# A change to a kernel

A Trainium2 kernel in raw Bass. Each change is traced through the code before it is run; then its result is given, and at the end why.

## The inputs

From the reference program:

~~~python
kernel_name = 'mk_flamingo_gated_d2_seqx_r4_d0dbe0'
~~~

The reference program's inputs, by name, type and shape:

~~~text
x: float32 [4, 512, 512]
ctx_512: float32 [4, 512, 128]
g_xattn: float32 [2]
g_ffn: float32 [2]
L0_ffn_w_gate: float32 [512, 8]
L0_ffn_w_gate_up: float32 [8, 512, 512]
L0_ffn_w_down: float32 [8, 256, 512]
L0_ffn_w_sh_gate_up: float32 [512, 2048]
L0_ffn_w_sh_down: float32 [1024, 512]
L1_ffn_gate_w: float32 [512, 32]
L1_ffn_wg: float32 [32, 512, 192]
L1_ffn_wu: float32 [32, 512, 192]
L1_ffn_wd: float32 [32, 192, 512]
L1_ffn_sg: float32 [512, 384]
L1_ffn_su: float32 [512, 384]
L1_ffn_sd: float32 [384, 512]
~~~

## The kernel

This version passes the check below. Parts that the changes do not touch are left out, as marked.

~~~python
from contextlib import ExitStack
import concourse.bass as bass
from concourse import mybir
ALU = mybir.AluOpType
ACT = mybir.ActivationFunctionType
AX = mybir.AxisListType
F32 = mybir.dt.float32
F32R = mybir.dt.float32r
I32 = mybir.dt.int32
P = 128
B, S, H = 4, 512, 512
TOK = B * S
TT = TOK // P
TPB = S // P
QH, KVH = 32, 8
D = H // QH
G = QH // KVH
KVD = KVH * D
EPS = 1e-5
UNITS = B * KVH
# ... lines 21 to 34 left out
RING_ORDER = [entry for k in range(KVH) for entry in ring_order(k)]
RING_BANK = {entry: i % 3 for i, entry in enumerate(RING_ORDER)}
RING_BANK[RING_ORDER[-1]] = 1
def make_attention(nc, layer, t):
    x = t["x"]
    with ExitStack() as ctx:
        def sb(name, shape, dt=F32):
            return ctx.enter_context(nc.sbuf_tensor(f"{name}_{layer}", shape, dt))
        def sem(name):
            return t["sem"]("attn_" + name)
        score_ps = ctx.enter_context(nc.psum_tensor(f"score_ps_{layer}", [P, 2, 2, S], F32))
        ring_ps = ctx.enter_context(nc.psum_tensor(f"ring_ps_{layer}", [P, 3, S], F32))
        out_ps = ctx.enter_context(nc.psum_tensor(f"out_ps_{layer}", [P, S], F32))
        xh = sb("xh", [P, TPB, 2, KVH, PAIR])
        ctx_tok = sb("ctx_tok", [P, TT, KVD])
        ctx_T = sb("ctx_T", [P, 2, TOK])
        k_hi, k_lo = sb("k_hi", [P, 2, TOK], F32R), sb("k_lo", [P, 2, TOK], F32R)
        v_ones = sb("v_ones", [P, RING, TPB, 32])
        stats, mean_var, rstd, minus_half = t["stats"], t["mean_var"], t["rstd"], t["minus_half"]
        gate_raw = sb("gate_raw", [P, 2])
        gate = t["gates"]
        q_raw = sb("q_raw", [P, 2, S])
        q_hi, q_lo = sb("q_hi", [P, 2, 2, S], F32R), sb("q_lo", [P, 2, 2, S], F32R)
        no_max = sb("no_max", [P // 4, 2, S])
        q_turned = sb("q_turned", [P, RING, 2, S], F32R)
        k_turned = sb("k_turned", [P, RING, S], F32R)
        maxima = sb("maxima", [P, 2, TPB, G])
        max_parts = sb("max_parts", [P, 2, TPB, 2 * G], F32R)
        max_rows = sb("max_rows", [2 * G, 2, S], F32R)
        probs = sb("probs", [P, 2, 2, 2, S])
# ... lines 65 to 76 stand in the diff
        max_placed = [sem("max_placed_even"), sem("max_placed_odd")]
# ... lines 78 to 87 stand in the diff
                step(B, k)
        def stage(b, k, lag):
            if isinstance(b, int) and not 0 <= b * KVH + k - lag < UNITS:
                return None
            return b * KVH + (k - lag)
        def batch_head(b, k, lag):
            return b + (k - lag) // KVH, (k - lag) % KVH
        def past(b, k, n):
            return not isinstance(b, int) or b * KVH + k >= n
        def turn_of(b, k):
            if k % 2 == 0 or (isinstance(b, int) and b == B):
                return None
            return b * (KVH // 2) + (k + 3) // 2
        def max_place(b, k, i):
            lag, n = LAG_MAX - (i + AHEAD) // SLOTS, (i + AHEAD) % SLOTS
            return lag, n, stage(b, k, lag)
        def ring(k, what, i=0):
            return ring_ps[:, RING_BANK[k, what, i], :]
# ... lines 106 to 126 stand in the diff
                    sp.nop(nofuse=True)
                if past(b, k, 2):
                    sp.wait_ge(placed[k % 2], b * (16 * PLACES * KVH // 2) + 16 * PLACES * (k // 2))
                    sp.nop(nofuse=True)
                half, rows = k // 4, slice((k % 4) * PAIR, (k % 4 + 1) * PAIR)
                for part, src in ((0, k_hi), (1, k_lo), (2, k_hi)):
# ... lines 133 to 139 stand in the diff
                                 ).then_inc(placed[k % 2], 16)
            def place_max(b, k):
                if (u := stage(b, k, LAG_NEG)) is None:
# ... lines 143 to 146 left out
                    sp.dma_start(q_turned[3 + 4 * part:P:64, slot, :, :].bitcast(F32),
                                 max_rows[part * G:(part + 1) * G, par, :].bitcast(F32)).then_inc(max_placed[par], 16)
            def step(b, k):
# ... lines 150 to 156 stand in the diff
            pool.memset(no_max[:], 0.0).then_inc(filled, 1)
            pool.memset(k_turned[:].bitcast(F32), -1.0).then_inc(filled, 1)
            pool.memset(v_ones[:], 0.0).then_inc(pool_set, 1)
# ... lines 160 to 162 left out
            def root(b, n=0):
                tiles = slice(b * TPB, (b + 1) * TPB)
                pool.wait_ge(ln_var, n + b + 1)
                pool.tensor_tensor(out=rstd[:, tiles], in0=mean_var[:, tiles, 1], in1=minus_half[:, tiles], op=ALU.pow
                                   ).then_inc(ln_rstd, 1)
            def put_v(b, k):
# ... lines 169 to 171 left out
                if past(b, k, LAG_MAX + RING):
                    pool.wait_ge(pv_done, TPB * u + (TPB - TPB * RING))
                    pool.nop(nofuse=True)
                pool.tensor_copy(v_ones[:, (k - LAG_MAX) % RING, :, 0:D], ctx_tok[:, bass.ds(bb * TPB, TPB), g * D:(g + 1) * D]
                                 ).then_inc(v_ready, 1)
            def split_max(b, k):
# ... lines 178 to 181 left out
                if past(b, k, LAG_NEG + 2):
                    pool.wait_ge(max_turned, u + (-1))
                pool.nop(nofuse=True)
                pool.tensor_copy(max_parts[:, par, :, 0:G], maxima[:, par, :, :]).then_inc(max_hi, 1)
                pool.wait_ge(max_hi, u + 1)
                pool.nop(nofuse=True)
                pool.tensor_tensor(out=max_parts[:, par, :, G:2 * G], in0=maxima[:, par, :, :],
                                   in1=max_parts[:, par, :, 0:G].bitcast(F32), op=ALU.subtract).then_inc(max_split, 1)
            def split_q(b, k):
                if (turn := turn_of(b, k)) is None:
                    return
                pair, half = (k + 3) // 2 % 2, (k + 3) // 4 % 2
                pool.wait_ge(q_copied, turn + 1)
                if past(b, k, 5):
                    for par in range(2):
                        pool.wait_ge(placed[par], b * (16 * PLACES * KVH // 2) + 32 * PLACES * ((k + 3) // 4 - 1))
# ... lines 198 to 204 stand in the diff
            def add_x(b, k):
                if (u := stage(b, k, LAG_OUT)) is None:
                    return
                bb, g = batch_head(b, k, LAG_OUT)
                xu = x[:, bass.ds(bb * TPB, TPB), g * (G * D):(g + 1) * (G * D)]
                pool.wait_ge(out_read, u + 1)
                pool.nop(nofuse=True)
                pool.tensor_tensor(out=xu, in0=xu, in1=scaled[:].rearrange("p (c h) d -> p c (h d)", c=TPB), op=ALU.add
# ... lines 213 to 225 stand in the diff
                put_v(b, k)
                split_q(b, k)
# ... lines 228 to 234 stand in the diff
            def ring_bank_free(b, k, what, i=0):
                at = RING_ORDER.index((k, what, i))
                for back in range(1, len(RING_ORDER)):
                    k0, what, i = RING_ORDER[at - back]
                    if RING_BANK[k0, what, i] != RING_BANK[RING_ORDER[at]]:
                        continue
                    b0, k0 = (b, k0) if back <= at else (b, k0 - KVH)
                    if isinstance(b0, int) and b0 * KVH + k0 < -KVH:
                        return
                    if what == "max":
                        _, n, u = max_place(b0, k0, i)
                        if u is not None:
                            return pe.wait_ge(max_taken, SLOTS * u + n + 1)
                    elif what == "neg":
                        if (u := stage(b0, k0, LAG_NEG)) is not None:
                            return pe.wait_ge(max_copied, u + 1)
                    elif what == "out":
                        if (u := stage(b0, k0, LAG_OUT)) is not None:
                            return pe.wait_ge(out_read, u + 1)
                    elif not isinstance(b0, int) or -3 <= b0 * KVH + k0 < UNITS:
                        return pe.wait_ge(q_copied, b0 * (KVH // 2) + (k0 + 3) // 2 + 1)
            def turn_q(b, k):
                if (turn := turn_of(b, k)) is None:
                    return
                pe.wait_ge(ln_done, b * TPB + (TPB if k < 4 else 2 * TPB))
# ... lines 260 to 264 left out
                mm.then_inc(q_turns, 1)
# ... lines 266 to 284 left out
            def score_for_max(b, k, i):
# ... lines 286 to 290 left out
                if n == 0:
                    pe.wait_ge(placed[par], 16 * PLACES * ((u + 2 - par) // 2) if isinstance(u, int) else
                               b * (16 * PLACES * KVH // 2) + 16 * PLACES * ((k - lag) // 2 + 1))
# ... lines 294 to 297 left out
            def score_for_exp(b, k, c, pair, a):
# ... lines 299 to 305 left out
                if a == 1 and (past(b, k, lag + 1) or n >= 2):
# ... lines 307 to 312 left out
            def probs_times_v(b, k, c):
                if (u := stage(b, k, LAG_EXP)) is None:
                    return
                if c == 0:
                    pe.wait_ge(v_ready, u + 1)
                    if past(b, k, LAG_EXP + 1):
# ... lines 319 to 326 left out
            def step(b, k):
                for d in range(SLOTS // 2):
                    c, pair = d // 2, d % 2
                    score_for_max(b, k, 2 * d)
                    score_for_exp(b, k, c + 1, pair, 1)
                    score_for_exp(b, k, c + 1, pair, 0)
                    score_for_max(b, k, 2 * d + 1)
                    if pair == 1:
                        probs_times_v(b, k, c)
                    if d == TURN_NEG_AT:
                        turn_max(b, k)
                    if d == TURN_Q_AT:
# ... lines 339 to 358 stand in the diff
                    return
                par = (k - LAG_NEG) % 2
                act.wait_ge(max_turned, u + 1)
                if past(b, k, LAG_NEG + 2):
                    act.wait_ge(max_placed[par], 16 * u + (0 if par == 0 else -16))
                act.activation(max_rows[:, par, :], ring(k, "neg")[0:2 * G, :], ACT.Copy).then_inc(max_copied, 1)
            def exp(b, k, c, pair):
# ... lines 366 to 368 left out
                if past(b, k, LAG_EXP + 1) or c >= 2:
# ... lines 370 to 372 left out
            def copy_out(b, k):
# ... lines 374 to 376 left out
                if past(b, k, LAG_OUT + 1):
                    act.wait_ge(out_turned, u + 0)
                act.activation(out_rows[:], out_ps[:], ACT.Copy).then_inc(out_copied, 1)
            def step(b, k):
                for n in range(2 * TPB):
                    exp(b, k, n // 2, n % 2)
                    if n == COPY_OUT_AT:
                        copy_out(b, k)
                    if n == COPY_NEG_AT:
# ... lines 386 to 402 stand in the diff
                dve.tensor_scalar(var, var, EPS, None, ALU.add).then_inc(ln_var, 1)
            def normalize(b, c):
                tile = slice(b * TPB + c, b * TPB + c + 1) if isinstance(b, int) else bass.ds(b * TPB + c, 1)
                dve.tensor_scalar(xh[:, c, :, :, :].rearrange("p a u e -> p u a e"),
# ... lines 407 to 431 stand in the diff
                    return
                par, c, h = (k - lag) % 2, n // G, n % G
                if n == 0 and past(b, k, lag + 2):
# ... lines 435 to 438 left out
            def scale_out(b, k):
# ... lines 440 to 445 left out
                if past(b, k, LAG_OUT + 1):
                    dve.wait_ge(x_added, u + 0)
# ... lines 448 to 467 stand in the diff
SOFT_SEMS = ("gathered_a", "gathered_b", "accumulated_a", "accumulated_b")
def make_ffn(nc, layer, t):
# ... lines 470 to 479 left out
    EVERY, DOWN = (4 * HC, 0) if layer == 0 else (3, TPB * FC)
# ... lines 481 to 484 left out
    with ExitStack() as ctx:
        def sb(name, shape, dt=F32):
            return ctx.enter_context(nc.sbuf_tensor(f"{name}_f{layer}", shape, dt))
        def sem(name):
            return t["sem"]("ffn_" + name)
        def soft_sem(name):
            return t["soft_sems"][layer][name]
        def dram(name, shape, dt=F32):
            return nc.dram_tensor(f"{name}_f{layer}", shape, dt, kind="Internal").ap()
        bank = ctx.enter_context(nc.psum_tensor(f"bank_f{layer}", [P, 8, 512], F32))
        xh_rows = dram("xh_rows", (ROWS, H))
        acc_rows = t["out"] if layer == 1 else dram("acc_rows", (ROWS, H))
        sched_dram = dram("sched_dram", (P, 3), I32)
        stats, mean_var, rstd, minus_half = t["stats"], t["mean_var"], t["rstd"], t["minus_half"]
        with ExitStack() as first_use:
            xh = first_use.enter_context(nc.sbuf_tensor(f"xh_f{layer}", [P, 2, TPB, H], F32))
        x_parts = sb("x_parts", [P, 2, HC, S], F32R)
        w_router = sb("w_router", [P, HC, E])
        logits_T = sb("logits_T", [E, S])
        logits = sb("logits", [P, TT, E])
        with ExitStack() as first_use:
            first_use.enter_context(nc.sbuf_tensor(f"w_gu_even_f{layer}", [P, HC, 2 * F], F32))
            slot_hot = first_use.enter_context(nc.sbuf_tensor(f"slot_hot_f{layer}", [P, HOTS, P], F32R))
            tile_hot = first_use.enter_context(nc.sbuf_tensor(f"tile_hot_f{layer}", [P, HOTS, 3, P], F32R))
# ... lines 509 to 527 left out
        ones_e, before, before_n = sb("ones_e", [P, E]), sb("before", [P, E]), sb("before_n", [P, E])
# ... lines 529 to 534 left out
        if layer == 1:
            w_sh_down = sb("w_sh_down", [P, FC, H])
        with ExitStack() as first_use:
            def sb_first(name, shape):
                return first_use.enter_context(nc.sbuf_tensor(f"{name}_f{layer}", shape, F32))
            w_sh_gate, w_sh_up = sb_first("w_sh_gate", [P, HC, FS]), sb_first("w_sh_up", [P, HC, FS])
            if layer == 0:
                w_sh_down = sb_first("w_sh_down", [P, FC, H])
            xT = sb_first("xT", [P, HC, TOK])
            silu_T, h_T = sb_first("silu_T", [P, NBK, S]), sb_first("h_T", [P, FC, S])
            w_sh_parts = first_use.enter_context(nc.sbuf_tensor(f"w_sh_parts_f{layer}", [P, 2, 2, HC, P], F32R))
# ... lines 546 to 549 left out
        ln_stats, ln_var, ln_rstd, ln_done = sem("ln_stats"), sem("ln_var"), sem("ln_rstd"), sem("ln_done")
        weights_in, spare_stored, const_set = (sem(n) for n in ("weights_in", "spare_stored", "const_set"))
        router_in = sem("router_in")
        xh_stored = [sem("xh_stored_even"), sem("xh_stored_odd")]
        xt_turned, xt_copied, lT_done, lT_copied, l_turned, logits_in = (sem(n) for n in
            ("xt_turned", "xt_copied", "lT_done", "lT_copied", "l_turned", "logits_in"))
        shifted, activated, chain = sem("shifted"), sem("activated"), sem("chain")
        mask_ready, ranked, ranks_read, y0_added = sem("mask_ready"), sem("ranked"), sem("ranks_read"), sem("y0_added")
        sched_ready, sched_out, sched_in = sem("sched_ready"), sem("sched_out"), sem("sched_in")
        places_ready, slot_hot_made, tile_hot_made, hot_used = (sem(n) for n in
            ("places_ready", "slot_hot_made", "tile_hot_made", "hot_used"))
        table_ready = sem("table_ready")
        gu_done, silu_done, h_done, y_done, y_read = (sem(n) for n in ("gu_done", "silu_done", "h_done", "y_done", "y_read"))
        acc_set, expert_w = sem("acc_set"), sem("expert_w")
        in_cols, gathered, xg_turned, xg_copied = sem("in_cols"), [soft_sem("gathered_a"), soft_sem("gathered_b")], sem("xg_turned"), sem("xg_copied")
        egu_done, esilu_done, eh_done, eh_turned, eh_copied, ey_done, ey_copied = (sem(n) for n in
            ("egu_done", "esilu_done", "eh_done", "eh_turned", "eh_copied", "ey_done", "ey_copied"))
        gu_hi_done, gu_split, dn_hi_done, dn_split, xg_hi, eh_hi = (sem(n) for n in
            ("gu_hi_done", "gu_split", "dn_hi_done", "dn_split", "xg_hi", "eh_hi"))
        sx_hi, sx_split, sw_hi, sw_split = sem("sx_hi"), sem("sx_split"), sem("sw_hi"), sem("sw_split")
        gate_done = sem("gate_done")
        out_cols = sem("out_cols")
# ... lines 572 to 575 left out
        block = ctx.enter_context(nc.Block())
        @block.sync
        def _(sp):
# ... lines 579 to 582 left out
            for b in range(B):
                sp.wait_ge(ln_done, TPB * b + TPB)
                sp.dma_start(xh_rows[b * S:(b + 1) * S, :].rearrange("(n p) d -> p n d", p=P), xh[:, b % 2, :, :]
# ... lines 586 to 601 left out
            sp.dma_start(acc_rows[0:S, :].rearrange("(n p) d -> p n d", p=P), x[:, 0:TPB, :]).then_inc(acc_set, 16)
# ... lines 603 to 626 left out
        def _(pool):
            pool.wait_ge(ln_var, 1)
            pool.tensor_tensor(out=rstd[:, TT - TPB:TT], in0=mean_var[:, TT - TPB:TT, 1], in1=minus_half[:, TT - TPB:TT],
                               op=ALU.pow).then_inc(ln_rstd, 1)
# ... lines 631 to 697 left out
            def step(i, half, others=None):
                if others is None:
                    others = others_landed(i - 2)
                pool.wait_ge(xg_turned, i + 3)
                gather(i + 4, half)
                scatter(i - 2, half, others)
# ... lines 704 to 723 left out
        def _(pe):
# ... lines 725 to 871 left out
            def step(i, half):
                e_down, e_next = expert_of(i - 2), expert_of(i + 1)
                turn_h(i - 1, 1 - half)
                turn_x(i + 2, half)
                down(i - 2, half, e_down)
                gate_up(i + 1, 1 - half, e_next)
# ... lines 878 to 903 left out
        def _(act):
# ... lines 905 to 934 left out
            def shared_x_hi(g):
                act.wait_ge(gu_done, g * FC)
                act.activation(x_parts[:, 0, :, :], xT[:, :, g * S:(g + 1) * S], ACT.Copy).then_inc(sx_hi, 1)
# ... lines 938 to 1007 left out
            def step(i, half):
                late = split_of(i - 1)
                with act.If(late != 0):
                    gu_hi(late, 1)
                silu(i, half)
                h_hi(i - 1, 1 - half)
                x_hi(i + 2, half)
                e = split_of(i)
                with act.If(e != 0):
                    gu_hi(e, 0)
                y_out(i - 2, half)
                with act.If(late != 0):
                    dn_hi(late)
# ... lines 1021 to 1051 left out
        def _(dve):
            def normalize(i):
                if i >= 2 * TPB:
                    dve.wait_ge(xt_turned, i - 2 * TPB + 1)
                    dve.wait_ge(xh_stored[i // TPB % 2], 16 * (i // (2 * TPB)))
                if i == TT - TPB:
                    dve.wait_ge(ln_rstd, 1)
                dve.tensor_scalar(xh[:, (i // TPB) % 2, i % TPB, :], x[:, i, :], mean_var[:, i, 0:1], rstd[:, i:i + 1],
                                  ALU.subtract, ALU.mult).then_inc(ln_done, 1)
# ... lines 1061 to 1063 left out
            for i in last:
                dve.bn_stats(stats[:, i, :], x[:, i, :]).then_inc(ln_stats, 1)
            dve.wait_ge(ln_stats, TPB)
            for i in last:
                dve.bn_aggr(mean_var[:, i, :], stats[:, i, :]).then_inc(ln_stats, 1)
            dve.wait_ge(ln_stats, 2 * TPB)
# ... lines 1070 to 1084 left out
            if layer == 0:
                dve.wait_ge(logits_in, B)
                then(dve.tensor_reduce(stat1[:], logits[:], AX.X, ALU.max))
                dve.tensor_tensor(above[:], logits[:], over_e(stat1), ALU.subtract).then_inc(shifted, 1)
# ... lines 1089 to 1139 left out
            def weights_of(k):
# ... lines 1141 to 1144 left out
                then(dve.tensor_tensor(entry[:, :, k, 2], entry_w[:], entry[:, :, k, 1].bitcast(F32), ALU.subtract))
            def over_t(a):
                return a[:, :, None].to_broadcast([P, E, TT])
            first_to, last_from = before, before_n
            def experts_ended():
                then(dve.tensor_copy(ends_i[:], ends_f[:]))
                then(dve.tensor_scalar(before[:], ends_f[:], tile_f[:, 0:1], None, ALU.is_le))
                then(dve.tensor_tensor(before_n[:], before[:], tiles_f[:], ALU.mult))
                then(dve.tensor_reduce(ncol[:, 0:1], before[:], AX.X, ALU.add))
                then(dve.tensor_reduce(ncol[:, 1:2], before_n[:], AX.X, ALU.add))
            def next_expert():
                then(dve.tensor_scalar(next_e[:], ncol[:, 0:1], 1.0, None, ALU.add))
                then(dve.tensor_scalar(has_next[:], next_e[:], float(E), None, ALU.is_lt))
                then(dve.tensor_tensor(next_e[:], next_e[:], has_next[:], ALU.mult))
                then(dve.tensor_tensor(has_next[:], ncol[:, 1:2], tile_f[:], ALU.is_equal))
            def schedule_of():
                then(dve.tensor_tensor(sched_f[:, 1:2], next_e[:], has_next[:], ALU.mult))
                then(dve.tensor_scalar(sched_f[:, 0:1], ncol[:, 0:1], float(E - 1), None, ALU.min))
                then(dve.tensor_scalar(turns_i[:, 0:1], ends_i[:, E - 1:E], 1, None, ALU.logical_shift_right))
                then(dve.tensor_scalar(turns_i[:, 1:2], turns_i[:, 0:1], 2.0, -1.0, ALU.mult, ALU.add))
                then(dve.tensor_scalar(turns_i[:, 2:3], turns_i[:, 0:1], 2.0, -2.0, ALU.mult, ALU.add))
            def turn_counts():
                then(dve.tensor_scalar(turns_i[:, 3:4], turns_i[:, 0:1], -1.0, None, ALU.add))
                then(dve.tensor_scalar(turns_i[:, 3:4], turns_i[:, 3:4], 1, None, ALU.logical_shift_right))
                then(dve.tensor_scalar(turns_i[:, 4:5], turns_i[:, 0:1], 1, 1, ALU.bitwise_and, ALU.bitwise_xor))
                then(dve.tensor_scalar(turns_i[:, 5:6], turns_i[:, 0:1], 2.0, -4.0, ALU.mult, ALU.add))
            def last_tokens():
                then(dve.tensor_scalar(first_to[:], cum_t[:, :, TT - 1], float(P), None, ALU.min))
                then(dve.tensor_scalar(last_from[:], tiles_f[:], float(P), float(-P), ALU.mult, ALU.add))
                then(dve.tensor_tensor(total_t[:], cum_t[:], over_t(last_from), ALU.is_le))
                then(dve.tensor_reduce(last_from[:], total_t[:], AX.X, ALU.add))
            def first_tokens():
                then(dve.tensor_tensor(total_t[:], cum_t[:], over_t(first_to), ALU.is_lt))
                then(dve.tensor_scalar(meets[:], first_to[:], float(P), float(TT), ALU.is_lt, ALU.mult))
                then(dve.tensor_reduce(first_to[:], total_t[:], AX.X, ALU.add))
                then(dve.tensor_tensor(first_to[:], first_to[:], meets[:], ALU.add))
            def experts_meet():
                then(dve.tensor_tensor(meets[:, 0:E - 1], first_to[:, 1:E], last_from[:, 0:E - 1], ALU.is_ge))
                then(dve.tensor_copy(meets[:, E - 1:E], ones_e[:, 0:1]))
                then(dve.scalar_tensor_tensor(meets[:], ends_f[:], tile_f[:, 0:1], meets[:], ALU.is_equal, ALU.mult))
                then(dve.tensor_reduce(has_next[:], meets[:], AX.X, ALU.add))
            def landing_counts():
                then(dve.tensor_scalar(sched_i[:, 2:3], tile_f[:], 1.0, None, ALU.add))
                then(dve.tensor_scalar(sched_i[:, 2:3], sched_i[:, 2:3], 1, None, ALU.logical_shift_right))
                then(dve.scalar_tensor_tensor(next_e[:], sched_i[:, 2:3], -1.0, has_next[:], ALU.add, ALU.add))
                then(dve.tensor_scalar(sched_i[:, 2:3], next_e[:], 16.0, 16.0, ALU.mult, ALU.max))
                dve.tensor_copy(sched_i[:, 0:2], sched_f[:]).then_inc(sched_ready, 1)
            def tile_one_hot(n):
# ... lines 1193 to 1195 left out
                dve.scalar_tensor_tensor(tile_hot[:, n % HOTS, :, :], count_f[:, None, :].to_broadcast([P, 3, P]),
                                         tile_of[:, i, k:k + 1],
                                         entry[:, i, k, :, None].bitcast(F32).to_broadcast([P, 3, P]),
# ... lines 1199 to 1204 left out
            def shared_x_lo(g):
                dve.wait_ge(sx_hi, g)
                dve.tensor_tensor(x_parts[:, 1, :, :], xT[:, :, g * S:(g + 1) * S], x_parts[:, 0, :, :].bitcast(F32),
                                  ALU.subtract).then_inc(sx_split, 1)
            def shared_w_lo(n, o):
                f = n % FC
                dve.wait_ge(sw_hi, 2 * (n - FC) + o + 1)
                dve.tensor_tensor(w_sh_parts[:, o, 1, :, :], (w_sh_up if o else w_sh_gate)[:, :, f * P:(f + 1) * P],
                                  w_sh_parts[:, o, 0, :, :].bitcast(F32), ALU.subtract).then_inc(sw_split, 1)
# ... lines 1214 to 1216 left out
            def gu_lo(e, piece):
                dve.wait_ge(gu_hi_done, 2 * e + (piece + 1))
                par = e % 2 if isinstance(e, int) else dve.snap(e % 2)
                rows = slice(piece * HC // 2, (piece + 1) * HC // 2)
                parts = w_gu_parts[:, bass.ds(par, 1), :, rows, :].rearrange("p a s d f -> p (a s) (d f)")
                dve.tensor_tensor(parts[:, 1, :], w_gu[:, bass.ds(par, 1), rows, :].rearrange("p a d f -> p (a d f)"),
                                  parts[:, 0, :].bitcast(F32), ALU.subtract).then_inc(gu_split, 1)
            def finish_table():
                dve.wait_ge(hot_used, PAIRS)
                part = tmp[:].rearrange("p t e -> p (t e)")[:, 0:P]
                then(dve.scalar_tensor_tensor(part, bank[:, TABLE_BANK, 0:P], 0.5, spare_f[:].to_broadcast([P, P]),
# ... lines 1228 to 1242 left out
            for n in range(FC, B * FC):
# ... lines 1244 to 1265 left out
                for c in range(TPB):
# ... lines 1267 to 1269 left out
                        shared_w_lo(n + 1, c)
                    dve.wait_ge(y_done, TPB * g + c + 1)
                    if c == 0:
# ... lines 1273 to 1282 stand in the diff
                return dve.value_load(sched[0:1, bass.ds(i, 1), 1:2].rearrange("a i c -> a (i c)"), min_val=0, max_val=E - 1)
            def dn_lo(e):
                dve.wait_ge(dn_hi_done, e + 1)
                par = e % 2 if isinstance(e, int) else dve.snap(e % 2)
                parts = w_dn_parts[:, bass.ds(par, 1), :, :, :].rearrange("p a s f h -> p (a s) (f h)")
                dve.tensor_tensor(parts[:, 1, :], w_dn[:, bass.ds(par, 1), :, :].rearrange("p a f h -> p (a f h)"),
                                  parts[:, 0, :].bitcast(F32), ALU.subtract).then_inc(dn_split, 1)
            def x_lo(i, half):
                dve.wait_ge(xg_hi, i + 1)
                rows_in(i + 2, half)
                dve.tensor_tensor(xg_T[:, half, 1, :, :].rearrange("p d m -> p (d m)"), bank[:, 6, :],
                                  xg_T[:, half, 0, :, :].rearrange("p d m -> p (d m)").bitcast(F32), ALU.subtract
                                  ).then_inc(xg_copied, 1)
            def h_lo(i, half):
                dve.wait_ge(eh_hi, i + 1)
                dve.tensor_tensor(hg_T[:, half, 1, :, :].rearrange("p f m -> p (f m)"), bank[0:FW, 7, 0:FK * P],
                                  hg_T[:, half, 0, :, :].rearrange("p f m -> p (f m)").bitcast(F32), ALU.subtract
                                  ).then_inc(eh_copied, 1)
            def times_up(i, half):
                dve.wait_ge(esilu_done, i + 1)
                if not isinstance(i, int) or i >= 2:
                    dve.wait_ge(eh_turned, i + (-1))
                dve.tensor_tensor(h_tok[:, half, :], silu_g[:, half, :], bank[:, half, F:2 * F], ALU.mult).then_inc(eh_done, 1)
            def step(i, half):
                late = split_of(i - 1)
                with dve.If(late != 0):
                    gu_lo(late, 1)
                times_up(i, half)
                h_lo(i - 1, 1 - half)
                x_lo(i + 2, half)
                e = split_of(i)
                with dve.If(e != 0):
                    gu_lo(e, 0)
                with dve.If(late != 0):
                    dn_lo(late)
# ... lines 1318 to 1333 left out
            step(2, 0)
            with dve.Fori(1, turns) as turn:
                step(turn * 2 + 1, 1)
                step(turn * 2 + 2, 0)
            h_lo(turns * 2, 0)
    return acc_rows
INPUTS = ["x", "ctx_512", "g_xattn", "g_ffn",
          "L0_ffn_w_gate", "L0_ffn_w_gate_up", "L0_ffn_w_down", "L0_ffn_w_sh_gate_up", "L0_ffn_w_sh_down",
          "L1_ffn_gate_w", "L1_ffn_wg", "L1_ffn_wu", "L1_ffn_wd", "L1_ffn_sg", "L1_ffn_su", "L1_ffn_sd"]
def build_program(nc, arg, out):
    with ExitStack() as ctx:
        x = ctx.enter_context(nc.sbuf_tensor("x_res", [P, TT, H], F32))
        ident = ctx.enter_context(nc.sbuf_tensor("ident", [P, P], F32))
        ident_r = ctx.enter_context(nc.sbuf_tensor("ident_r", [P, P], F32R))
        gates = ctx.enter_context(nc.sbuf_tensor("gates", [P, 2], F32))
        stats = ctx.enter_context(nc.sbuf_tensor("stats", [P, TT, 6], F32))
        mean_var = ctx.enter_context(nc.sbuf_tensor("mean_var", [P, TT, 2], F32))
        rstd = ctx.enter_context(nc.sbuf_tensor("rstd", [P, TT], F32))
        minus_half = ctx.enter_context(nc.sbuf_tensor("minus_half", [P, TT], F32))
        ident_made = ctx.enter_context(nc.semaphore("ident_made"))
        soft_sems = [{name: ctx.enter_context(nc.semaphore(f"{name}_{layer}")) for name in SOFT_SEMS}
                     for layer in range(2)]
        sems = {}
        def sem(name):
            if name not in sems:
                sems[name] = ctx.enter_context(nc.semaphore(name))
            return sems[name]
# ... lines 1361 to 1371 left out
        shared = {"sem": sem, "soft_sems": soft_sems, "x": x, "ident": ident, "ident_r": ident_r, "gates": gates,
                  "stats": stats, "mean_var": mean_var, "rstd": rstd, "minus_half": minus_half,
                  "ctx": arg["ctx_512"], "ctx_T": arg["ctx_T"], "g_xattn": arg["g_xattn"], "g_ffn": arg["g_ffn"],
# ... lines 1375 to 1386 left out
        layer0["x_rows"] = arg["x"].rearrange("b s d -> (b s) d")
        make_attention(nc, 0, layer0)
        layer1["x_rows"] = make_ffn(nc, 0, layer0)
# ... lines 1390 to 1393 left out
def kernel(**inputs):
# ... lines 1395 to 1399 left out
    turned = np.asarray(inputs["ctx_512"]).transpose(2, 0, 1).reshape(2, KVH // 2, 1, D, TOK)
    laid_out = {name: inputs[name] for name in INPUTS}
    laid_out["ctx_T"] = np.broadcast_to(turned, (2, KVH // 2, 2, D, TOK)).reshape(2, P, TOK).transpose(1, 0, 2)
# ... lines 1403 to 1410 left out
~~~

## The check

Each version is built for the chip and then run in the instruction-level simulator with its race detector on. The run must end, and the outputs must be finite and agree with the reference within bounds. A version can fail by a data race, a semaphore race, a deadlock, NaN or inf, wrong values, a read of memory that it has not written, or a refusal by the build. The simulator fills memory that was never written with NaN and refuses most reads of bytes that still belong to an earlier tile.

## Change 1, to the kernel above

~~~diff
--- before.py
+++ after.py
@@ -65,12 +65,14 @@
         out_rows = sb("out_rows", [P, S])
         recip = sb("recip", [P, SLOTS])
         scaled = sb("scaled", [P, SLOTS, D])
-        ctx_loaded, ctx_T_loaded, gate_loaded = sem("ctx_loaded"), sem("ctx_T_loaded"), sem("gate_loaded")
-        x_loaded = [sem(f"x_loaded_{b}") for b in range(B)]
+        ctx_loaded, gate_loaded = sem("ctx_loaded"), sem("gate_loaded")
+        ctx_T_loaded = [sem(f"ctx_T_loaded_{b}") for b in range(B)]
+        x_first, x_loaded = [sem(f"x_first_{c}") for c in range(TPB)], [sem(f"x_loaded_{b}") for b in range(B)]
         ln_stats, ln_var, ln_rstd, ln_done = sem("ln_stats"), sem("ln_var"), sem("ln_rstd"), sem("ln_done")
         gate_ready, pool_set, filled = sem("gate_ready"), sem("pool_set"), sem("filled")
         k_hi_made, k_lo_made, v_gated, v_ready = sem("k_hi_made"), sem("k_lo_made"), sem("v_gated"), sem("v_ready")
         q_turns, q_copied, q_hi_made, q_split = sem("q_turns"), sem("q_copied"), sem("q_hi_made"), sem("q_split")
+        second_q = sem("second_q")
         placed = [sem("placed_even"), sem("placed_odd")]
         max_scored, max_taken = sem("max_scored"), sem("max_taken")
         max_hi, max_split, max_turned, max_copied = sem("max_hi"), sem("max_split"), sem("max_turned"), sem("max_copied")
@@ -78,10 +80,8 @@
         scored, exped, pv_done = sem("scored"), sem("exped"), sem("pv_done")
         out_copied, out_turned = sem("out_copied"), sem("out_turned")
         recip_ready, out_read, x_added = sem("recip_ready"), sem("out_read"), sem("x_added")
-        def steps(eng, step):
-            for k in range(KVH):
-                step(0, k)
-            with eng.Fori(1, B) as b:
+        def steps(step):
+            for b in range(B):
                 for k in range(KVH):
                     step(b, k)
             for k in range(LAG_OUT):
@@ -106,21 +106,23 @@
         block = ctx.enter_context(nc.Block())
         @block.sync
         def _(sp):
+            def load_ctx_T(b):
+                sp.dma_start(ctx_T[:, :, b * S:(b + 1) * S], t["ctx_T"][:, :, b * S:(b + 1) * S]).then_inc(ctx_T_loaded[b], 16)
             def load_x(b):
                 sp.dma_start(x[:, b * TPB:(b + 1) * TPB, :],
                              t["x_rows"][b * S:(b + 1) * S, :].rearrange("(n p) d -> p n d", p=P)).then_inc(x_loaded[b], 16)
-            load_x(0)
-            sp.dma_start(ctx_T[:], t["ctx_T"]).then_inc(ctx_T_loaded, 16)
-            for i, g in enumerate((t["g_xattn"], t["g_ffn"])):
-                sp.dma_start(gate_raw[:, i:i + 1], g[layer:layer + 1].rearrange("(a n) -> a n", a=1).to_broadcast([P, 1])
-                             ).then_inc(gate_loaded, 16)
-            sp.dma_start(ctx_tok[:], t["ctx"].rearrange("b (n p) d -> p (b n) d", p=P)).then_inc(ctx_loaded, 16)
-            for b in range(1, B):
-                load_x(b)
+            for c in range(TPB):
+                sp.dma_start(x[:, c, :], t["x_rows"][c * P:(c + 1) * P, :]).then_inc(x_first[c], 16)
+            for b in range(B):
+                load_ctx_T(b)
+                if b == 0:
+                    sp.dma_start(ctx_tok[:], t["ctx"].rearrange("b (n p) d -> p (b n) d", p=P)).then_inc(ctx_loaded, 16)
+                else:
+                    load_x(b)
             def place(b, k):
                 if stage(b, k, 0) is None:
                     return
-                sp.wait_ge(k_lo_made, b + 1)
+                sp.wait_ge(k_lo_made, 2 * b + 2)
                 sp.nop(nofuse=True)
                 if past(b, k, RING):
                     sp.wait_ge(scored, b * (2 * TPB * KVH) + 2 * TPB * (k - RING + 1))
@@ -133,7 +135,10 @@
                     sp.dma_start(k_turned[part:P:4, k, :].bitcast(F32), src[rows, half, bass.ds(b * S, S)].bitcast(F32)
                                  ).then_inc(placed[k % 2], 16)
                 sp.dma_start(q_turned[3:P:4, k, :, :].bitcast(F32), no_max[:]).then_inc(placed[k % 2], 16)
-                sp.wait_ge(q_split, b * (KVH // 2) + (2 * (k // 4) + 2))
+                sp.wait_ge(q_split, b * (KVH // 2) + (2 * (k // 4) + 1))
+                sp.nop(nofuse=True)
+                if (b, k) == (0, 0):
+                    sp.wait_ge(second_q, 2)
                 sp.nop(nofuse=True)
                 for part, src in ((0, q_hi), (1, q_hi), (2, q_lo)):
                     sp.dma_start(q_turned[part:P:4, k, :, :].bitcast(F32), src[rows, half, :, :].bitcast(F32)
@@ -150,7 +155,7 @@
                 place(b, k)
                 place_max(b, k)
             sp.wait_ge(filled, 2)
-            steps(sp, step)
+            steps(step)
         @block.gpsimd
         def _(pool):
             pool.memset(minus_half[:], -0.5).then_inc(pool_set, 1)
@@ -198,7 +203,7 @@
                         pool.nop(nofuse=True)
                 pool.nop(nofuse=True)
                 pool.tensor_copy(q_hi[:, half, pair, :], q_raw[:, pair, :]).then_inc(q_hi_made, 1)
-                pool.wait_ge(q_hi_made, turn + 1)
+                pool.wait_ge(q_hi_made, max(1, turn))
                 pool.nop(nofuse=True)
                 pool.tensor_tensor(out=q_lo[:, half, pair, :], in0=q_raw[:, pair, :], in1=q_hi[:, half, pair, :].bitcast(F32),
                                    op=ALU.subtract).then_inc(q_split, 1)
@@ -213,13 +218,12 @@
                                    ).then_inc(x_added, 1)
             root(0)
             split_q(-1, 5)
-            split_q(-1, 7)
             pool.wait_ge(ctx_loaded, 16)
             pool.wait_ge(gate_ready, 1)
             pool.tensor_scalar(ctx_tok[:], ctx_tok[:], gate[:, 0:1], None, ALU.mult).then_inc(v_gated, 1)
             def step(b, k):
-                if isinstance(b, int) and b == 0 and 0 < k < B:
-                    root(k)
+                if k == 2 and b < B - 1:
+                    root(b + 1)
                 split_max(b, k)
                 if isinstance(b, int) and b == 0 and k == LAG_MAX:
                     pool.wait_ge(v_gated, 1)
@@ -228,7 +232,7 @@
                 add_x(b, k)
                 if isinstance(b, int) and b == B and k >= 1:
                     root(k - 1, B)
-            steps(pool, step)
+            steps(step)
         @block.tensor
         def _(pe):
             ident, ident_r = t["ident"], t["ident_r"]
@@ -339,20 +343,25 @@
                         turn_q(b, k)
                     if d == TURN_OUT_AT:
                         turn_out(b, k)
-            steps(pe, step)
+            steps(step)
         @block.scalar
         def _(act):
+            for i, g in enumerate((t["g_xattn"], t["g_ffn"])):
+                act.dma_start(gate_raw[:, i:i + 1], g[layer:layer + 1].rearrange("(a n) -> a n", a=1).to_broadcast([P, 1])
+                              ).then_inc(gate_loaded, 16)
             act.wait_ge(gate_loaded, 32)
             act.activation(gate[:], gate_raw[:], ACT.Tanh).then_inc(gate_ready, 1)
-            act.wait_ge(ctx_T_loaded, 16)
-            for b in range(B):
+            def round_k(b):
+                act.wait_ge(ctx_T_loaded[b], 16)
                 act.activation(k_hi[:, :, b * S:(b + 1) * S], ctx_T[:, :, b * S:(b + 1) * S], ACT.Copy).then_inc(k_hi_made, 1)
             def copy_q(b, k):
                 if (turn := turn_of(b, k)) is None:
                     return
                 act.wait_ge(q_turns, turn + 1)
-                if past(b, k, 1):
-                    act.wait_ge(q_split, turn + (-1))
+                if turn == 3:
+                    act.wait_ge(second_q, 2)
+                elif turn >= 2:
+                    act.wait_ge(q_split, max(1, turn - 2))
                 act.activation(q_raw[:, (k + 3) // 2 % 2, :], ring(k, "q"), ACT.Copy).then_inc(q_copied, 1)
             def copy_max(b, k):
                 if (u := stage(b, k, LAG_NEG)) is None:
@@ -386,17 +395,20 @@
                         copy_max(b, k)
                     if n == COPY_Q_AT:
                         copy_q(b, k)
+            round_k(0)
             copy_q(-1, 5)
             copy_q(-1, 7)
-            steps(act, step)
+            for b in range(1, B):
+                round_k(b)
+            steps(step)
         @block.vector
         def _(dve):
-            def moments(b, n=0):
-                tiles = range(b * TPB, (b + 1) * TPB)
-                for i in tiles:
-                    dve.bn_stats(stats[:, i, :], x[:, i, :]).then_inc(ln_stats, 1)
+            def moments_of_tile(b, c):
+                i = b * TPB + c
+                dve.bn_stats(stats[:, i, :], x[:, i, :]).then_inc(ln_stats, 1)
+            def moments_of_batch(b, n=0):
                 dve.wait_ge(ln_stats, 2 * TPB * (n + b) + TPB)
-                for i in tiles:
+                for i in range(b * TPB, (b + 1) * TPB):
                     dve.bn_aggr(mean_var[:, i, :], stats[:, i, :]).then_inc(ln_stats, 1)
                 dve.wait_ge(ln_stats, 2 * TPB * (n + b) + 2 * TPB)
                 var = mean_var[:, b * TPB:(b + 1) * TPB, 1]
@@ -407,25 +419,43 @@
                                   x[:, tile, :].rearrange("p t (u a e) -> p (t u) a e", u=KVH, a=2),
                                   mean_var[:, tile, 0:1].rearrange("p a o -> p (a o)"), rstd[:, tile],
                                   ALU.subtract, ALU.mult).then_inc(ln_done, 1)
-            def next_batch(b, n):
+            def next_batch(b, k, n):
                 c, rest = divmod(n, 4)
-                if rest:
-                    return
-                if c == 0:
-                    dve.wait_ge(ln_rstd, B)
-                    dve.wait_ge(q_turns, b * (KVH // 2) + KVH // 2)
-                normalize(b + 1 if isinstance(b, int) else (b + 1) % B, c)
-            def split_k(b):
+                if b + 1 >= B or rest:
+                    return
+                if k == 1:
+                    if c == 0:
+                        dve.wait_ge(x_loaded[b + 1], 16)
+                    moments_of_tile(b + 1, c)
+                elif k == 2 and c == 0:
+                    moments_of_batch(b + 1)
+                elif k == 3 and c < 2:
+                    split_k(b + 1, c)
+                elif k == KVH // 2:
+                    if c == 0:
+                        dve.wait_ge(ln_rstd, b + 2)
+                        dve.wait_ge(q_turns, b * (KVH // 2) + KVH // 2)
+                    normalize(b + 1, c)
+            def split_k(b, half):
                 dve.wait_ge(k_hi_made, b + 1)
                 cols = slice(b * S, (b + 1) * S)
-                dve.tensor_tensor(k_lo[:, :, cols], ctx_T[:, :, cols], k_hi[:, :, cols].bitcast(F32), ALU.subtract
+                dve.tensor_tensor(k_lo[:, half, cols], ctx_T[:, half, cols], k_hi[:, half, cols].bitcast(F32), ALU.subtract
                                   ).then_inc(k_lo_made, 1)
-            dve.wait_ge(x_loaded[0], 16)
-            moments(0)
+            def split_second_q():
+                dve.wait_ge(q_copied, 2)
+                dve.tensor_copy(q_hi[:, 0, 1, :], q_raw[:, 1, :]).then_inc(second_q, 1)
+                dve.wait_ge(second_q, 1)
+                dve.tensor_tensor(q_lo[:, 0, 1, :], q_raw[:, 1, :], q_hi[:, 0, 1, :].bitcast(F32), ALU.subtract).then_inc(second_q, 1)
+            for c in range(TPB):
+                dve.wait_ge(x_first[c], 16)
+                moments_of_tile(0, c)
+            moments_of_batch(0)
             dve.wait_ge(ln_rstd, 1)
             for c in range(TPB):
                 normalize(0, c)
-            split_k(0)
+            for half in range(2):
+                split_k(0, half)
+            split_second_q()
             def take_max(b, k, i):
                 lag, n, u = max_place(b, k, i)
                 if u is None:
@@ -448,20 +478,17 @@
                 dve.tensor_tensor(scaled[:], turned_out[:, :, 0:D],
                                   recip[:, :, None].to_broadcast([P, SLOTS, D]), ALU.mult).then_inc(out_read, 1)
             def step(b, k):
-                if isinstance(b, int) and b == 0 and 0 < k < B:
-                    dve.wait_ge(x_loaded[k], 16)
-                    moments(k)
-                    split_k(k)
-                if isinstance(b, int) and b == B and k >= 1:
+                if b == B and k >= 1:
                     dve.wait_ge(x_added, KVH * k)
-                    moments(k - 1, B)
+                    for c in range(TPB):
+                        moments_of_tile(k - 1, c)
+                    moments_of_batch(k - 1, B)
                 for n in range(SLOTS):
                     take_max(b, k, n)
                     if n == SCALE_AT:
                         scale_out(b, k)
-                    if k == KVH // 2:
-                        next_batch(b, n)
-            steps(dve, step)
+                    next_batch(b, k, n)
+            steps(step)
             dve.wait_ge(x_added, UNITS)
 SCHED = P + 8
 PRODUCTS = ((0, 0), (0, 1), (1, 0))
@@ -1273,10 +1300,22 @@
                         dve.wait_ge(y_read, TPB * g)
                     xc = x[:, g * TPB + c, :]
                     dve.scalar_tensor_tensor(xc, bank[:, 6 + c % 2, :], gate[:, 0:1], xc, ALU.mult, ALU.add).then_inc(y_read, 1)
-                    if g == 1:
-                        (experts_ended, next_expert, schedule_of, turn_counts)[c]()
-                    if g == 2:
-                        (last_tokens, first_tokens, experts_meet, landing_counts)[c]()
+                    if (g, c) == (1, 0):
+                        experts_ended()
+                    if (g, c) == (1, 1):
+                        next_expert()
+                    if (g, c) == (1, 2):
+                        schedule_of()
+                    if (g, c) == (1, 3):
+                        turn_counts()
+                    if (g, c) == (2, 0):
+                        last_tokens()
+                    if (g, c) == (2, 1):
+                        first_tokens()
+                    if (g, c) == (2, 2):
+                        experts_meet()
+                    if (g, c) == (2, 3):
+                        landing_counts()
                     if c + 1 == TPB and g + 1 < B:
                         tile_one_hots(used + DOWN + HOTS // 2)
             def split_of(i):
~~~

### Trace

1. The hunks in diff order.
- Semaphores: `ctx_T_loaded` is split per batch; `x_first[c]` and `second_q` are new.
- `steps`: the dynamic loop over b = 1..3 becomes a Python loop, so b is always an int.
- sync: x batch 0 loads per tile and ctx_T per batch. `place` waits on `k_lo_made` 2b+2, on `q_split` lowered by one, and on `second_q` 2 at (0,0).
- gpsimd: `q_hi_made` wait becomes `max(1, turn)`, `split_q(-1, 7)` is gone, and `root(b + 1)` runs at k == 2.
- tensor: only the call to `steps` changes.
- scalar: gate loads and `round_k(b)` move here; the `copy_q` waits change.
- vector: moments are cut per tile, `next_batch(b, k, n)` is new, `split_k` goes by half, and `split_second_q` writes `q_hi/q_lo[:, 0, 1, :]`.
- ffn: a tuple dispatch becomes eight ifs.

2. Loads. `x_first[c]` gets 16 from one DMA, and vector waits for 16 before tile c. `load_x(b)` for b = 1..3 gives `x_loaded[b]` 16, awaited at (b-1, 1), c == 0. `round_k(b)` waits `ctx_T_loaded[b]` 16 before reading those columns. The Trainium skill's DMA page says the full 16 means that all data landed, and each semaphore has one DMA. For batch 0, `split_k` reads ctx_T after `k_hi_made` 1, which follows that wait. Closed.

3. Turn numbers, from `return b * (KVH // 2) + (k + 3) // 2` with KVH = 8: (-1,5) is 0, (-1,7) is 1, (0,1) is 2, (0,3) is 3, (0,5) is 4, (0,7) is 5. Then (3,1) is 14, (3,3) is 15, (3,5) is 16 and (3,7) is 17. The guard returns None only for even k or b == B, so turns 16 and 17 exist.

4. Does the split count still fit without turn 1 on gpsimd? After turn 0 `q_hi_made` is 1 and the wait is max(1,0) = 1. At turn 2 the count is 2 and the wait 2; at turn 15 it is 15 and 15. `q_split` has the same count. `place(0,0)` waits 1 (turn 0) plus `second_q` 2 (turn 1). `place(0,4)` waits 3, turns 0, 2, 3. `place(1,0)` waits 5, turns 0, 2..5. Closed.

5. Can scalar overwrite `q_raw` too early? Turn 2 writes pair 0, last read by turn 0, and waits `q_split` max(1,0) = 1. Turn 3 writes pair 1, read by vector, and waits `second_q` 2. Turn 4 waits 2, which is turn 2 done. Turn 5 waits 3, turn 3 done. Closed.

6. `split_second_q`: pair is (7+3)//2 % 2 = 1 and half is 10//4 % 2 = 0, matching `q_hi[:, 0, 1, :]`. It waits `q_copied` 2, copies, waits its own `second_q` 1, then subtracts. The second vector instruction therefore has its completion wait. Inputs `q_raw` and `q_hi` start at partition 0. The next writer of that slot is turn 5 on gpsimd, which waits for `placed` values behind `place`, itself behind `second_q`. Closed.

7. Key halves: `split_k(b, half)` increments `k_lo_made` twice per batch. `place(b, k)` waits 2b+2, so 2 for batch 0 and 8 for batch 3. Batch 3 is split at step (2,3), n = 0 and n = 4. Closed.

8. Moments and roots. Batch 1: tiles at (0,1), n = 0, 4, 8, 12 as far as SLOTS reaches (SLOTS = TPB·G = 16, as `c, h = n // G, n % G` implies). `moments_of_batch(1)` is at (0,2), n = 0; its `ln_stats` wait is 8+4 = 12, and 8 + 4 increments give it. gpsimd `root(1)` waits `ln_var` 2. Vector then waits `ln_rstd` b+2 = 2 at (0,4). Might gpsimd blocked in `root` at the head of step (b,2) starve vector before n = 0? What precedes on vector is step (b,1) and `take_max(b, 2, 0)`. The bodies needed to exclude this fully are partly left out, but gpsimd has issued all of step (b,1) by then.

9. Normalization count. Only `normalize` increments `ln_done`. The prologue gives TPB = 4. `next_batch` calls `normalize(b + 1, c)` at k == KVH // 2 = 4, n = 0, 4, 8, 12, for b = 0, 1, 2: 12 more. At b = 3 the line `if b + 1 >= B or rest:` returns for every n. The total is 16. Before the change the call was `normalize(... (b + 1) % B, c)` for the looped batches, with a batch 0 repeat at b = 3, so the total was 4 + 16 = 20.

10. Who needs more than 16? The unchanged tensor lines read `if (turn := turn_of(b, k)) is None: return`, then `pe.wait_ge(ln_done, b * TPB + (TPB if k < 4 else 2 * TPB))`.
- (-1,5): -4 + 8 = 4, met.
- (0,5): 8, met by batch 1 at step (0,4).
- (1,5): 12, met.
- (2,5): 16, met.
- (3,1) and (3,3): 12 + 4 = 16, met.
- (3,5): turn 16, wait 12 + 8 = 20, against a final count of 16.

11. Could the call at (3,5) be skipped or the count come from elsewhere? `step` calls `turn_q(b, k)` at `d == TURN_Q_AT` for each k, and `steps` runs b = 0..3, k = 0..7. Neither `turn_of` nor `turn_q` is in a hunk. The FFN's `ln_done` is another name, with prefix `ffn_`, and its block comes after this one. Layer 0 starts this semaphore's use, so nothing is left over. The old total of 20 equals the old demand at (3,5) exactly, which confirms the arithmetic. The tensor queue stops for ever at step (3,5).

12. Consequences: no later scores or products are issued, so `take_max`, `exp` and `add_x` starve. Vector never sees `x_added` reach UNITS = 32, and its final wait hangs too.

13. FFN hunk: the eight ifs call the same functions in the same (g, c) order as the tuples did. Closed.

14. Weighing. Steps 2 to 7 and 13 close. Step 8 leaves only a small question over hidden lines. Step 10 is certain on every schedule: vector no longer performs the wrapped normalization of b = 3, while the tensor engine still takes turns 16 and 17 and waits for `ln_done` 20. The forecast is a deadlock in layer 0 attention.

Verdict before the run: it deadlocks (chance of passing: 3 in 100).

### Result

The version deadlocked.

~~~text
DeadlockException: Deadlock detected!
simulate(): machine quiescent with 9 timeline(s) still parked — deadlock:
  Core 0: PE waits for DVE, DVE waits for PE.
  The program has branches, so an instruction said to be still to come may never run.
  Core 0: PE is stuck at I-3894 (EventSemaphore, just before kernel.py:267): attn_ln_done (Sem126) is 16 and must be >= 20. DVE I-16897 (TensorScalarPtr, kernel.py:418) would add 1, but comes 534 instructions after I-6506, where DVE is stuck; 15 more instructions would add to it.
  Core 0: DVE is stuck at I-6506 (TensorReduce, kernel.py:468): attn_max_scored (Sem141) is 464 and must be >= 465. PE I-3901 (Matmult, kernel.py:300) would add 1, but comes 6 instructions after I-3894, where PE is stuck; 559 more instructions would add to it.
  Core 0: PL is stuck at I-1180 (EventSemaphore, just before kernel.py:205): attn_q_copied (Sem135) is 16 and must be >= 17. ACT I-5172 (Activation, kernel.py:365) would add 1, but comes 1 instruction after I-5171, where ACT is stuck; 19 more instructions would add to it.
  Core 0: SP is stuck at I-652 (DMACopy, kernel.py:152): attn_max_copied (Sem146) is 28 and must be >= 29. ACT I-5193 (Activation, kernel.py:373) would add 1, but comes 15 instructions after I-5171, where ACT is stuck; 35 more instructions would add to it.
  Core 0: ACT is stuck 
~~~

## Trying a fix

Step 10 found it: PE at I-3894 has `attn_ln_done` 16 and needs 20, the demand of turn 16 at (3,5). DVE's stop at `attn_max_scored` 464 of 465 follows. The wait must stop at TT = 16, since turns 16 and 17 feed no unit.

~~~diff
--- before.py
+++ after.py
@@ -261,5 +261,5 @@
                 if (turn := turn_of(b, k)) is None:
                     return
-                pe.wait_ge(ln_done, b * TPB + (TPB if k < 4 else 2 * TPB))
+                pe.wait_ge(ln_done, min(b * TPB + (TPB if k < 4 else 2 * TPB), TT))
                 ring_bank_free(b, k, "q")
                 first, pair = (4 if k < 4 else 0), (k + 3) // 2 % 2
~~~

The prologue's 4 normalizations and the 12 of `next_batch` now meet every demand. Turns 16 and 17 read the finished batch 3 in `xh`, which vector no longer overwrites; no `place` uses them. Keeping both turns preserves the counts of `q_turns`, `q_copied` and `q_split`, so `ring_bank_free` still gets its 17 and 18. The remaining risk is a later fault, in the tail or in left-out lines, that the deadlock hid; it appears small. Chance of passing: 90 in 100.

The patched version passed the check.

The run confirms that 16 normalizations meet every wait on `ln_done`, and no second fault showed; the patched version was not run on a chip. The patch cures the fault: the capped wait still covers all of batch 3, and no batch 4 exists. The lines in which `turn_q` reads its input are left out, so that turns 16 and 17 read `xh` is inferred. It gives up no overlap that the code shows, but turns 16 and 17 remain as unused work. Restoring the pass at b = 3 in `next_batch` would also need its `ln_rstd` wait held at 4.

## Why change 1 failed

A wait needs enough increments that can run before it. The rule comes from the code and the message. In the base kernel the repeated pass over batch 0 gave the last four increments that the look-ahead turns 16 and 17 wait for: no unit used its values, but its increments were counted. A chip would hang too, as the hang page of the Trainium skill lists unsatisfiable semaphore waits as a cause.

The trace in hindsight. Steps 9 and 10 decided it, and `attn_q_copied` at 16 agrees with turns 0 to 15 in step 3.

Step 1 is false in that `round_k(b)` moves to scalar: the rounding into `k_hi` stood there before, and only the gate loads move from sync.

Step 12 is false in "its final wait hangs too": DVE is parked earlier, in the TensorReduce I-6506, and never reaches `dve.wait_ge(x_added, UNITS)`. The same step is loose about `exp` and `add_x`: ACT is parked one instruction before the copy in `copy_q`, and PL in `split_q` on `q_copied` 17, so both are held by turn 16 itself.

Step 8 rested on left-out bodies when it left open whether `root` could starve vector. The failing run got past all three such roots, since `ln_done` reached 16, and the patched version ran to its end. SLOTS = 16 was inferred from an index formula. The trace named no second fault, and the run of the patched version showed none.

To carry over. When a change takes away increments, as here by cutting off the wrapped pass of a loop's last trip, total those that can still run before each wait on that semaphore and compare them with the count that it needs. Include the waits of look-ahead work for a batch that does not exist.
